# A change to a kernel

A Trainium2 kernel in raw Bass. Each change is traced through the code before it is run; then its result is given, and at the end why.

## The inputs

From the reference program:

~~~python
kernel_name = 'mk_flamingo_gated_d2_seqx_r8_9332f6'
~~~

The reference program's inputs, by name, type and shape:

~~~text
x: float32 [16, 128, 128]
ctx_512: float32 [16, 77, 64]
g_xattn: float32 [2]
g_ffn: float32 [2]
L0_xattn_Wq: float32 [128, 128]
L0_xattn_Wkv: float32 [256, 64]
L0_xattn_Wo: float32 [128, 128]
L0_ffn_gate_w: float32 [128, 8]
L0_ffn_w1: float32 [8, 128, 512]
L0_ffn_w2: float32 [8, 512, 128]
L1_xattn_Wq: float32 [128, 128]
L1_xattn_bq: float32 [128]
L1_xattn_Wk: float32 [64, 128]
L1_xattn_bk: float32 [128]
L1_xattn_Wv: float32 [64, 128]
L1_xattn_bv: float32 [128]
L1_xattn_Wo: float32 [128, 128]
L1_xattn_bo: float32 [128]
L1_ffn_Wr: float32 [8, 128]
L1_ffn_br: float32 [8]
L1_ffn_W1: float32 [8, 512, 128]
L1_ffn_b1: float32 [8, 512]
L1_ffn_W2: float32 [8, 128, 512]
L1_ffn_b2: float32 [8, 128]
L1_ffn_gamma: float32 [128]
L1_ffn_beta: float32 [128]
~~~

## The kernel

This version passes the check below. Parts that the changes do not touch are left out, as marked.

~~~python
from contextlib import ExitStack
import concourse.bass as bass
from concourse import mybir
F32 = mybir.dt.float32
I32 = mybir.dt.int32
U32 = mybir.dt.uint32
BF16 = mybir.dt.bfloat16
ALU = mybir.AluOpType
ACT = mybir.ActivationFunctionType
AX = mybir.AxisListType
P = 128
B = 16
D = 128
T = 128
KL = 77
C = 64
H = 16
HD = D // H
E = 8
F = 512
FC = F // P
EPS = 1e-5
SCALE = HD ** -0.5
NTOK = B * T
NPAIR = 2 * NTOK
REGION = P + NTOK
ROW = D + 2
NT = 39
UN = 4
VW = 18
VB = H * VW
VPAD = 32 - VW
G = 4
DEEP = 9
L_GROUPS = ((0, 2), (2, 6), (6, 10), (10, 14), (14, 16))
class Step:
    def __init__(self, c, i=None):
        self.c, self.i = c, i
    def back(self, n):
        return Step(self.c - n, self.i)
    def at(self, mult, add=0):
        v = self.c * mult + add
        return v if self.i is None else self.i * (UN * mult) + v
    def lap(self, n, mult, add=0):
        v = (self.c // n) * mult + add
        return v if self.i is None else self.i * (UN // n * mult) + v
    def slot(self, n):
        return self.c % n
class Stage:
    def __init__(self, sem, n, every=1, base=0):
        self.sem, self.n, self.every, self.base = sem, n, every, base
    def wait(self, eng, b, k=None):
        v = b.lap(self.every, self.n, self.base + (self.n if k is None else k))
        if not isinstance(v, int) or v > self.base:
            eng.wait_ge(self.sem, v)
class Ring:
    def __init__(self, sems, per, n=0):
        self.sems, self.per = sems, per
        self.done = [per * len(range(r, n, UN)) for r in range(UN)]
    def __getitem__(self, r):
        return self.sems[r]
    def wait(self, eng, b):
        r = b.slot(UN)
        v = b.lap(UN, self.per, self.per + self.done[r])
        if not isinstance(v, int) or v > self.done[r]:
            eng.wait_ge(self.sems[r], v)
def pipeline(eng, n, lead, deep, step):
    trips = (n - lead) // UN
    for s in range(lead):
        step(Step(s))
    with eng.Fori(0, trips) as i:
        for u in range(UN):
            step(Step(lead + u, i))
    for s in range(lead + trips * UN, n + deep):
        step(Step(s))
def build(nc, a, out):
    ctx = ExitStack()
    with ctx:
        def sb(name, shape, dt=F32):
            return ctx.enter_context(nc.sbuf_tensor(name, shape, dt))
        def sem(name):
            return ctx.enter_context(nc.semaphore(name))
# ... lines 83 to 95 left out
        def part(user, p, n, dt=F32):
            words = n if dt == F32 else n // 2
            o = taken[user]
            taken[user] += words
            assert o + words <= 5300
            ap = room[0:p, o:o + words]
            return ap if dt == F32 else ap.bitcast(dt)
# ... lines 103 to 162 left out
        ob = [sb(f"ob{r}", [P, 2, D]) for r in range(UN)]
        obx = wb1[:, :].rearrange("p (k b d) -> p k b d", k=2, b=B)
        mix = wa1[:, 0:B * D].rearrange("p (b d) -> p b d", b=B)
        nrm = wa1[:, B * D:2 * B * D].rearrange("p (b d) -> p b d", b=B)
        res = wa2[:, 0:B * D].rearrange("p (b d) -> p b d", b=B)
        lst = sb("lst", [P, 2, 6])
        lmv = sb("lmv", [P, B, 2])
        lrs = sb("lrs", [P, 4, B])
        ident = sb("ident", [P, P])
        identb = sb("identb", [P, P], BF16)
# ... lines 173 to 212 left out
        bank = [ctx.enter_context(nc.psum_tensor(f"bank{i}", [P, 512], F32)) for i in range(8)]
        xg_dram = nc.dram_tensor("xg_rows", [E * REGION, ROW], F32, kind="Internal").ap()
        o_dram = [nc.dram_tensor(f"o_rows{l}", [NPAIR + NT * P, D], F32, kind="Internal").ap() for l in range(2)]
        ld = {k: sem("ld_" + k) for k in
              ("x0", "x1", "x2", "x3", "ctx", "w0", "g0", "w1", "wa1", "wa2", "wb1", "wb2", "bias")}
        phase = sem("phase")
        const = sem("const")
        own = {e: sem("own_" + e) for e in ("pool", "dve", "act", "pe")}
        told = {k: sem("m_" + k) for k in
                ("ident", "rows", "vz", "consts", "tg", "ctxT", "ctxS", "wT", "w", "perm", "woT", "woS", "late") + tuple(
                    f"{k}{l}" for l in range(2) for k in ("k", "v", "kzd", "kza", "vd", "va", "count", "tiles"))}
        def tell(eng, name):
            eng.sem_inc(told[name], 1)
        def hear(eng, name):
            eng.wait_ge(told[name], 1)
        counts = {e: 0 for e in own}
        def linker(eng, name):
            def link(ins):
                counts[name] += 1
                ins.then_inc(own[name], 1)
                eng.wait_ge(own[name], counts[name])
            return link
        ONE = dict(cmb=2, ln1=2, rs1=3, xn=1, t1=1, c1=1, q=1, qe=1, sc=4, mx=4, mp=2, mt=1, mtc=1, st=4, ex=4,
                   pv=4, od=1, ot=1, rc=2, nt=1, ns=1, wo=1, x2=1,
                   xt=1, xtc=1, id=3, wc=1, m1=1, act=FC, m2=1, oc=1)
        PAIR = dict(f1=4, rs2=2, f2=2, t2=1, c2=1, lg=1, f3=9, ew=1, rk=1, f4=9)
        both = {k: sem(f"s_{k}") for k in ONE | PAIR}
        per_tile = ("xt", "xtc", "id", "wc", "m1", "act", "m2", "oc")
        layers = [
            {k: Stage(both[k], n, 1, l * n * (NT if k in per_tile else 0 if k == "cmb" else B)) for k, n in ONE.items()}
            | {k: Stage(both[k], n, 2, l * n * (B // 2)) for k, n in PAIR.items()}
            for l in range(2)]
        l_row = [sem(f"l_row{g}") for g in range(4)]
        l_sum, l_mv, l_rs = sem("l_sum"), sem("l_mv"), sem("l_rs")
        l_nrm, l_gam, l_res = sem("l_nrm"), sem("l_gam"), sem("l_res")
        l_store, l_bet = sem("l_store"), sem("l_bet")
        def rings(name, per, n):
            sems = [sem(f"{name}{r}") for r in range(UN)]
            return [Ring(sems, per, l * n) for l in range(2)]
        s_xg = rings("s_xg", 16, NT)
        s_os = rings("s_os", 16, NT)
        s_ob = rings("s_ob", 32, B)[0]
        s_sc = [sem(f"s_sc{r}") for r in range(2)]
        SC_LAYER = 64 * B // 4
        block = ctx.enter_context(nc.Block())
        def end_phase(eng):
            eng.drain().then_inc(phase, 1)
        def apart(eng):
            eng.nop(nofuse=True)
        def seq(b):
            return slice(b.c * D, (b.c + 1) * D)
        def live(b):
            return 0 <= b.c < B
        def steps(step):
            for s in range(B + DEEP):
                step(Step(s))
        def by_group(ap, o):
            return ap[:, :].rearrange("p (g r) -> p g r", g=G)[:, :, o:o + G]
        def live_pair(b):
            return b.c % 2 == 1 and live(b)
        def row(v):
            return v.rearrange("(o d) -> o d", o=1)
        LATE = [
# ... lines 276 to 286 left out
        def tile_live(t):
            return t.i is not None or 0 <= t.c < NT
        @block.sync
        def _(sp):
            def load(dst, src, key):
                sp.dma_start(dst, src).then_inc(ld[key], 16)
            load(ctx_nat[:, :, :], a["ctx_512"].rearrange("b k c -> k b c"), "ctx")
            load(wkv_nat[:, :, :], a["L0_xattn_Wkv"].rearrange("(s o) c -> o s c", s=2), "w0")
# ... lines 295 to 303 left out
            def load_rest():
                load(wa1[:, :].rearrange("p (e f) -> p e f", e=E), a["L0_ffn_w1"].rearrange("e d f -> d e f"), "wa1")
                load(wa2[:, :].rearrange("p (e c d) -> p e c d", e=E, c=FC),
                     a["L0_ffn_w2"].rearrange("e (c p) d -> p e c d", p=P), "wa2")
                with nc.allow_non_contiguous_dma(reason="two biases of 128 numbers, reordered"):
                    for dst, src in LATE:
                        load(dst, src, "w1")
                load(wb1[:, :].rearrange("p (e c d) -> p e c d", e=E, c=FC),
                     a["L1_ffn_W1"].rearrange("e (c p) d -> p e c d", p=P), "wb1")
                load(wb2[:, :].rearrange("p (e f) -> p e f", e=E), a["L1_ffn_W2"].rearrange("e d f -> d e f"), "wb2")
            def attention():
                S = layers[1]
                for c in range(B):
                    s = Step(c)
                    S["cmb"].wait(sp, s.back(UN))
                    for k in range(2):
                        sp.dma_start(ob[s.slot(UN)][:, k, :], o_dram[0][k * NTOK + c * T:k * NTOK + (c + 1) * T, :])\
                            .then_inc(s_ob[s.slot(UN)], 16)
            def load_tiles(l):
                S = layers[l]
                hear(sp, f"tiles{l}")
                for r in range(2):
                    sp.wait_ge(s_sc[r], 64 + SC_LAYER * (l + 1))
                row = sp.alloc_register(f"row{l}")
                def tile(t):
                    S["xt"].wait(sp, t.back(UN))
                    apart(sp)
                    S["id"].wait(sp, t.back(UN))
                    apart(sp)
                    sp.reg_load(row, r_row[0:1, bass.ds(t.at(1), 1)])
                    r = sp.snap(row, min_val=0, max_val=E * REGION - P)
                    sp.dma_start(xg[t.slot(UN)][:, :], xg_dram[bass.ds(r, P), :]).then_inc(s_xg[l][t.slot(UN)], 16)
                pipeline(sp, NT, UN, 0, tile)
            load_rest()
            load_tiles(0)
            sp.wait_ge(phase, 8)
            attention()
            hear(sp, "late")
            layers[1]["ex"].wait(sp, Step(B - 1))
            load(b2_rows.rearrange("p (e f) -> p e f", e=E)[:, :, 0:D], a["L1_ffn_b2"].partition_broadcast(P), "bias")
            load_tiles(1)
            sp.wait_ge(phase, 16)
            def pair_rows(k, g):
                return o_dram[1][k * NTOK + 4 * g * T:k * NTOK + 4 * (g + 1) * T, :].rearrange("(b p) d -> p b d", b=4)
            for g in range(4):
                for k in range(2):
                    sp.dma_start(obx[:, k, 4 * g:4 * (g + 1), :], pair_rows(k, g)).then_inc(l_row[g], 16)
            for b in range(0, B, 2):
                sp.wait_ge(l_res, b + 2)
                sp.dma_start(out[b:b + 2].rearrange("b p d -> p b d"), res[:, b:b + 2, :]).then_inc(l_store, 16)
            sp.wait_ge(l_store, 16 * B // 2)
        @block.gpsimd
        def _(pool):
            link = linker(pool, "pool")
            def fill(out_, pattern, base, mult, keep=ALU.not_equal, value=1.0):
                link(pool.affine_select(out=out_, in_=out_, compare_op=keep, fill=value, base=base,
                                        pattern=pattern, channel_multiplier=mult))
            def iota(out_, pattern, base, mult):
                pool.iota(out_, pattern=pattern, base=base, channel_multiplier=mult,
                          allow_small_or_imprecise_dtypes=True).then_inc(own["pool"], 1)
                counts["pool"] += 1
            link(pool.memset(ident[:, :], 0.0))
            fill(ident[:, :], [[-1, P]], 0, 1)
            tell(pool, "ident")
            link(pool.memset(rows[:, :, :], 1.0))
            fill(rows[:, :, :], [[-HD, G], [-32, G]], 0, 1, ALU.is_ge, 0.0)
            fill(rows[:, :, :], [[HD, G], [32, G]], HD - 1, -1, ALU.is_ge, 0.0)
            link(pool.memset(zero_row[:, :], 0.0))
            link(pool.memset(ctxT[C:C + 1, :], 1.0))
            tell(pool, "rows")
            link(pool.memset(v_x[:, :], 0.0))
            for g in range(G):
                link(pool.memset(v_h[:, :, 4 * g:4 * g + 4, 16 + g % 2:17 + g % 2], 1.0))
            tell(pool, "vz")
            link(pool.memset(mhalf[:, :], -0.5))
# ... lines 379 to 382 left out
            one = of_head[:, 6 * G:7 * G]
            link(pool.tensor_tensor(four, pair[:, :, 0, :], pair[:, :, 1, :], ALU.add))
            link(pool.tensor_tensor(two, four[:, 0:2, :], four[:, 2:4, :], ALU.add))
            link(pool.tensor_tensor(one, two[:, 0, :], two[:, 1, :], ALU.add))
            link(pool.tensor_scalar(less[:, :, :], one.unsqueeze(2).to_broadcast([P, G, KL]), -1.0, None, ALU.mult))
            for r in range(2):
                link(pool.memset(mxp[r][:, :], 0.0))
# ... lines 390 to 408 left out
            def rsqrt(stage_, b, out_, tmp, var, exp_):
                apart(pool)
                pool.tensor_scalar(tmp, var, EPS, None, ALU.add).then_inc(stage_.sem, 1)
                stage_.wait(pool, b, 1)
                pool.tensor_tensor(out_, tmp, exp_, ALU.pow).then_inc(stage_.sem, 1)
            def attention(l):
                S = layers[l]
                def scatter(b, j, ks=(0, 1)):
                    at = b.c - 1 + j
                    for k in ks:
                        pool.indirect_dma_start(
                            out=xg_dram, in_=xfa[:, at, :], in_offset=None,
                            out_offset=bass.IndirectOffsetOnAxis(ap=slots[:, at, k:k + 1], axis=0),
                        ).then_inc(s_sc[b.c // 2 % 2], 16)
                def step(s):
# ... lines 424 to 439 left out
                    if live(b2):
                        r = b2.slot(2)
                        hi = by_group(mxp[r], 0)
                        lo = by_group(mxp[r], G)
                        m = mx[r][:, :].rearrange("p (i j) -> p i j", i=G)
                        S["mx"].wait(pool, b2)
                        S["mt"].wait(pool, b2.back(2))
                        pool.tensor_copy(hi, m).then_inc(S["mp"].sem, 1)
                        S["mp"].wait(pool, b2, 1)
                        pool.tensor_tensor(lo, m, hi, ALU.subtract).then_inc(S["mp"].sem, 1)
                    if live_pair(b8):
                        S["f4"].wait(pool, b8, 4)
                        S["f2"].wait(pool, b8)
                        scatter(b8, 0, (0,))
                        if b8.c == B - 1:
                            scatter(b8, 0, (1,))
                            scatter(b8, 1)
                    if live_pair(b9) and b9.c < B - 1:
                        scatter(b9, 0, (1,))
                        scatter(b9, 1)
                return step
            def scatter_tiles(l):
                S = layers[l]
                def tile(t):
                    S["oc"].wait(pool, t)
                    S["id"].wait(pool, t)
                    apart(pool)
                    pool.indirect_dma_start(
                        out=o_dram[l], in_=o_sb[t.slot(UN)][:, :], in_offset=None,
                        out_offset=bass.IndirectOffsetOnAxis(ap=ids[t.slot(UN)][:, :], axis=0),
                    ).then_inc(s_os[l][t.slot(UN)], 16)
                pipeline(pool, NT, UN, 0, tile)
                for r in range(UN):
                    pool.wait_ge(s_os[l][r], s_os[l].done[r] + 16 * len(range(r, NT, UN)))
            for l in range(2):
                steps(attention(l))
                end_phase(pool)
                pool.wait_ge(phase, 4 + 8 * l)
                scatter_tiles(l)
                end_phase(pool)
                pool.wait_ge(phase, 8 + 8 * l)
            def finish(b):
                pool.wait_ge(l_nrm, b + 1)
                pool.tensor_tensor(nrm[:, b, :], nrm[:, b, :], gam[:, :], ALU.mult).then_inc(l_gam, 1)
                pool.wait_ge(l_gam, b + 1)
                pool.tensor_tensor(res[:, b, :], nrm[:, b, :], x[:, b * D:(b + 1) * D], ALU.add).then_inc(l_res, 1)
            pool.wait_ge(l_bet, 1)
            for n, (lo, hi) in enumerate(L_GROUPS):
                eps_, r_, q_, nq = (lrs[:, k, lo:hi] for k in range(4))
                pool.wait_ge(l_mv, hi)
                pool.tensor_scalar(eps_, lmv[:, lo:hi, 1], EPS, None, ALU.add).then_inc(l_rs, 1)
                pool.wait_ge(l_rs, 4 * n + 1)
                pool.tensor_tensor(r_, eps_, mhalf[:, 0:hi - lo], ALU.pow).then_inc(l_rs, 1)
                pool.wait_ge(l_rs, 4 * n + 2)
                pool.tensor_tensor(q_, lmv[:, lo:hi, 0], r_, ALU.mult).then_inc(l_rs, 1)
                pool.wait_ge(l_rs, 4 * n + 3)
                pool.tensor_scalar(nq, q_, -1.0, None, ALU.mult).then_inc(l_rs, 1)
                for b in range(*(L_GROUPS[n - 1] if n else (0, 0))):
                    finish(b)
            for b in range(*L_GROUPS[-1]):
                finish(b)
        @block.tensor
        def _(pe):
            link = linker(pe, "pe")
            def mm(out_, lhsT, rhs, start=True, stop=True):
                return pe.matmul(out_, lhsT, rhs, start=start, stop=stop)
            def tr(out_, in_, n, idn=ident):
                return pe.transpose(out_, in_, idn[0:n, 0:n])
            def set_up(l):
                if l == 0:
                    hear(pe, "ident")
                    pe.wait_ge(ld["w0"], 16 * 3)
                    tr(bank[0][:, 0:P], w_nat[:, 0, :], P)
                    tr(bank[0][0:C, P:2 * P], wkv_nat[:, 0, :], P)
                    link(tr(bank[0][0:C, 2 * P:3 * P], wkv_nat[:, 1, :], P))
                    tell(pe, "wT")
                    pe.wait_ge(ld["ctx"], 16)
                    for b in range(B):
                        ins = tr(bank[2 + b // 6][0:C, b % 6 * KL:(b % 6 + 1) * KL], ctx_nat[:, b, :], KL)
                    link(ins)
                    tell(pe, "ctxT")
                    hear(pe, "w")
                    hear(pe, "rows")
                    hear(pe, "ctxS")
                    k0, v_banks = 5, (2, 3, 4, 0)
                else:
                    pe.wait_ge(ld["w1"], 16 * len(LATE))
                    S = layers[0]
                    S["x2"].wait(pe, Step(B - 1))
# ... lines 529 to 532 left out
                for g in range(3):
                    n = min(6, B - 6 * g) * KL
                    ins = mm(bank[k0 + g][:, 0:n], wk[l][:, :], ctxT[:, 6 * g * KL:6 * g * KL + n])
                link(ins)
# ... lines 537 to 545 left out
            def attention(l):
                S = layers[l]
                def scores_for_max(b, gs):
                    S["qe"].wait(pe, b)
                    if b.c == 0 and 0 in gs:
                        hear(pe, f"kzd{l}")
                        hear(pe, f"kza{l}")
                    for g in gs:
                        S["ex"].wait(pe, b.back(1), g + 1)
                        rows32 = slice(32 * g, 32 * g + 32)
                        mm(bank[g][:, 0:G * KL], q_s[b.slot(2)][rows32, :],
                           kz[rows32, :, b.c * KL:(b.c + 1) * KL]).then_inc(S["sc"].sem, 1)
                def keep_clock(n):
                    for _ in range(n):
                        mm(bank[5][:, 2 * T:4 * T], identb[:, :], wide[:, :])
                def scores(b, js):
                    for j in js:
                        for g in range(G):
                            if j == 0:
                                S["mx"].wait(pe, b, g + 1)
                            rows32 = slice(32 * g, 32 * g + 32)
                            mm(bank[g][0:KL, j * T:(j + 1) * T], kz[rows32, j, b.c * KL:(b.c + 1) * KL],
                               q_s[b.slot(2)][rows32, :], j == 0, False)
                def less_max(b):
                    S["mtc"].wait(pe, b)
                    for j in range(G):
                        for g in range(G):
                            rows32 = slice(32 * g, 32 * g + 32)
                            ins = mm(bank[g][0:KL, j * T:(j + 1) * T], less[rows32, j, :], mxs[rows32, :],
                                     False, j == G - 1)
                            if j == G - 1:
                                ins.then_inc(S["st"].sem, 1)
# ... lines 578 to 590 left out
                def step(s):
# ... lines 592 to 605 left out
                    if live(b3):
                        S["mp"].wait(pe, b3)
                        S["qe"].wait(pe, Step(min(b3.c + 1, B - 1)))
                        tr(bank[4][:, 2 * P:2 * P + T // 2].bitcast(BF16), mxp[b3.slot(2)][:, :], P, identb)\
                            .then_inc(S["mt"].sem, 1)
# ... lines 611 to 624 left out
                    if live(b5):
                        S["ns"].wait(pe, b5)
                        ins = mm(bank[6][:, 3 * P:4 * P], ons[:, :], wo[l][:, :], True, l == 0)
                        if l == 1:
                            ins = mm(bank[6][:, 3 * P:4 * P], one_row[:, :], bo_row[:, :], False, True)
                        ins.then_inc(S["wo"].sem, 1)
                    if live(b1):
# ... lines 632 to 644 left out
                    if live_pair(b7):
                        S["f3"].wait(pe, b7, 8)
                        r0, r1 = bank[7][:, 272:280], bank[7][:, 280:288]
                        mm(r0, tri[:, :], mb[:, 0, :], True, False)
                        mm(r0, onesb[:, :], cum[:, :], False, True)
                        mm(r1, tri[:, :], mb[:, 1, :], True, False)
                        mm(r1, onesb[:, :], mb[:, 0, :], False, False)
                        mm(r1, onesb[:, :], cum[:, :], False, True).then_inc(S["rk"].sem, 1)
                return step
            def experts(l):
                S = layers[l]
                e_reg = [pe.alloc_register(f"expert{l}_{k}") for k in range(UN)]
                def load_expert(t):
                    apart(pe)
                    pe.reg_load(e_reg[t.slot(UN)], r_exp[0:1, bass.ds(t.at(1), 1)])
                def expert_of(t):
                    return pe.snap(e_reg[t.slot(UN)], min_val=0, max_val=(E - 1) * F)
                def step(s):
                    t1, t2 = s.back(1), s.back(2)
                    if tile_live(s):
                        s_xg[l].wait(pe, s)
                        S["xtc"].wait(pe, s.back(1))
                        tr(bank[0][:, 0:P], xg[s.slot(UN)][:, 0:D], P).then_inc(S["xt"].sem, 1)
                        load_expert(s)
                    if tile_live(t1):
                        S["xtc"].wait(pe, t1)
                        S["act"].wait(pe, t1.back(2))
                        bk = bank[1 + t1.slot(2)]
                        S["wc"].wait(pe, t1)
                        for c in range(FC):
                            ins = mm(bk[:, c * P:(c + 1) * P], w1s[t1.slot(2)][:, c * P:(c + 1) * P],
                                     xgT[t1.slot(2)][:, :])
                        ins.then_inc(S["m1"].sem, 1)
                    if tile_live(t2):
                        S["oc"].wait(pe, t2.back(2))
                        bk, e2 = bank[5 + t2.slot(2)], expert_of(t2)
                        for c in range(FC):
                            S["act"].wait(pe, t2, c + 1)
                            ins = mm(bk[:, 0:D], hidT[t2.slot(2)][:, c * P:(c + 1) * P],
                                     wa2[:, bass.ds(e2 + c * D, D)], c == 0, c == FC - 1)
                        ins.then_inc(S["m2"].sem, 1)
                return step
            set_up(0)
            hear(pe, "woS")
            hear(pe, "consts")
            pe.wait_ge(ld["g0"], 16 * 3)
            for l in range(2):
                S = layers[l]
                steps(attention(l))
                S["f4"].wait(pe, Step(B - 1), 6)
                link(mm(bank[7][:, 0:E], onesb[:, :], cum[:, :]))
                tell(pe, f"count{l}")
                if l == 0:
                    set_up(1)
                    pe.wait_ge(ld["wa1"], 16)
                    pe.wait_ge(ld["wa2"], 16)
                else:
                    pe.wait_ge(ld["wb1"], 16)
                    pe.wait_ge(ld["wb2"], 16)
                    for g in range(2 * E):
                        src = (wb1 if g < E else wb2)[:, g % E * F:(g % E + 1) * F]
                        if g >= 4:
                            pe.wait_ge(w_copied, g - 3)
                        for c in range(FC):
                            ins = tr(bank[g % 4][:, c * P:(c + 1) * P], src[:, c * P:(c + 1) * P], P)
                        ins.then_inc(w_turned, 1)
                end_phase(pe)
                pe.wait_ge(phase, 4 + 8 * l)
                pipeline(pe, NT, 8, 2, experts(l))
                end_phase(pe)
                pe.wait_ge(phase, 8 + 8 * l)
        @block.scalar
        def _(act):
            link = linker(act, "act")
            def copy(out_, in_):
                return act.activation(out_, in_, ACT.Copy)
            def heads(l, c, g, src):
                return copy(v_h[:, 4 * c:4 * c + 4, G * g:G * g + G, HD * (g % 2):HD * (g % 2) + HD],
                            src.rearrange("p (b g j d) -> p g b j d", b=4, g=G, j=G)[:, g])
            def set_up(l):
                if l == 0:
                    hear(act, "ctxT")
                    for g in range(3):
                        n = min(6, B - 6 * g) * KL
                        link(copy(ctxT[0:C, 6 * g * KL:6 * g * KL + n], bank[2 + g][0:C, 0:n]))
                    tell(act, "ctxS")
                    hear(act, "perm")
                    act.wait_ge(ld["g0"], 16 * 3)
                    link(act.activation(tg[:, :], g_in[:, :], ACT.Tanh))
                    tell(act, "tg")
                    chunks, k0, v_banks = (1,), 5, (2, 3, 4, 0)
                else:
                    chunks, k0, v_banks = (0, 1, 2), 0, (3, 4, 5, 6)
                hear(act, f"k{l}")
                for g in chunks:
                    n = min(6, B - 6 * g) * KL
                    for j in range(G):
                        link(act.activation(kz[:, j, 6 * g * KL:6 * g * KL + n], bank[k0 + g][:, 0:n], ACT.Identity,
# ... lines 743 to 759 left out
            def attention(l):
                S = layers[l]
                def exps(b, g):
                    S["st"].wait(act, b, g + 1)
                    S["pv"].wait(act, b.back(2), g + 1)
                    act.activation(probs[b.slot(2)][g][:, :], bank[g][0:KL, :], ACT.Exp).then_inc(S["ex"].sem, 1)
# ... lines 766 to 813 left out
            def experts(l):
                S = layers[l]
                func = ACT.Gelu_apprx_tanh if l == 0 else ACT.Relu
                c_reg = [act.alloc_register(f"column{l}_{k}") for k in range(UN)]
                def step(s):
                    if tile_live(s):
                        S["xt"].wait(act, s)
                        S["m1"].wait(act, s.back(2))
                        copy(xgT[s.slot(2)][:, :], bank[0][:, 0:P]).then_inc(S["xtc"].sem, 1)
                    t = s.back(1)
                    if tile_live(t):
                        S["m1"].wait(act, t)
                        S["m2"].wait(act, t.back(2))
                        bk, hid = bank[1 + t.slot(2)], hidT[t.slot(2)]
                        if l == 0:
                            act.activation(hid[:, :], bk[:, :], func).then_inc(S["act"].sem, FC)
                        else:
                            act.reg_load(c_reg[t.slot(UN)], r_col[0:1, bass.ds(t.at(1), 1)])
                            e4 = act.snap(c_reg[t.slot(UN)], min_val=0, max_val=(E - 1) * FC)
                            for c in range(FC):
                                act.activation(hid[:, c * P:(c + 1) * P], bk[:, c * P:(c + 1) * P], func,
                                               bias=b1_cols[:, bass.ds(e4 + c, 1)]).then_inc(S["act"].sem, 1)
                return step
            set_up(0)
            hear(act, "consts")
            for l in range(2):
                if l == 1:
                    hear(act, "late")
                steps(attention(l))
                if l == 0:
                    set_up(1)
                else:
                    for g in range(2 * E):
                        act.wait_ge(w_turned, g + 1)
                        dst = (wa1 if g < E else wa2)[:, g % E * F:(g % E + 1) * F]
                        copy(dst, bank[g % 4][:, :]).then_inc(w_copied, 1)
                end_phase(act)
                act.wait_ge(phase, 4 + 8 * l)
                pipeline(act, NT, 8, 1, experts(l))
                end_phase(act)
                act.wait_ge(phase, 8 + 8 * l)
            for n, (lo, hi) in enumerate(L_GROUPS):
                act.wait_ge(l_rs, 4 * n + 4)
                for b in range(lo, hi):
                    act.activation(nrm[:, b, :], mix[:, b, :], ACT.Identity, scale=lrs[:, 1, b:b + 1],
                                   bias=lrs[:, 3, b:b + 1]).then_inc(l_nrm, 1)
        @block.vector
        def _(_dve):
            dve = nc.vector
            link = linker(dve, "dve")
            def bc3(ap, n):
                return ap.unsqueeze(1).to_broadcast([P, n, ap.shape[1]])
            def inner(ap, n):
                return ap.unsqueeze(2).to_broadcast([P, ap.shape[1], n])
            def order_heads(dst, src):
                for k in range(2):
                    link(dve.tensor_copy(dst.rearrange("p (k i c d) -> p k c i d", k=2, i=4, c=2)[:, k],
                                         src.rearrange("p (k c i d) -> p k c i d", k=2, i=4, c=2)[:, k]))
            def heads(c, g, src):
                return dve.tensor_copy(v_h[:, 4 * c:4 * c + 4, G * g:G * g + G, HD * (g % 2):HD * (g % 2) + HD],
                                       src.rearrange("p (b g j d) -> p g b j d", b=4, g=G, j=G)[:, g])
            def set_up(l):
                if l == 0:
                    link(dve.memset(wk[0][C:C + 1, :], 0.0))
                    link(dve.memset(wv[0][C:C + 1, :], 0.0))
                    hear(dve, "wT")
                    link(dve.tensor_copy(wk[0][0:C, :], bank[0][0:C, P:2 * P]))
                    link(dve.tensor_copy(wq[0][:, :], bank[0][:, 0:P]))
                    link(dve.tensor_copy(wv[0][0:C, :], bank[0][0:C, 2 * P:3 * P]))
# ... lines 883 to 889 left out
                    for g in (0, 2):
                        n = min(6, B - 6 * g) * KL
                        for j in range(G):
                            link(dve.tensor_scalar(kz[:, j, 6 * g * KL:6 * g * KL + n], bank[5 + g][:, 0:n],
                                                   mask[:, j:j + 1], None, ALU.mult))
                    tell(dve, "kzd0")
                    v_banks = (2, 3, 4, 0)
# ... lines 897 to 905 left out
            def late():
                link(dve.tensor_scalar(bqs[:, :], bq[:, :], SCALE, None, ALU.mult))
                link(dve.tensor_scalar(gam[:, :], gam[:, :], tg[:, 3:4], None, ALU.mult))
                link(dve.tensor_scalar(bet[:, :], bet[:, :], tg[:, 3:4], None, ALU.mult))
                tell(dve, "late")
            def norm_stats(stage_, b, src, st_, mv_, k0):
                apart(dve)
                dve.bn_stats(st_, src).then_inc(stage_.sem, 1)
                stage_.wait(dve, b, k0 + 1)
                apart(dve)
                dve.bn_aggr(mv_, st_).then_inc(stage_.sem, 1)
            def attention(l):
                S = layers[l]
                def step(s):
                    b2, b5, b7, b8 = (s.back(n) for n in (2, 5, 7, 8))
                    if live(s):
                        if l == 1:
                            cm = S["cmb"]
                            s_ob.wait(dve, s)
                            for k in range(2):
                                if k:
                                    cm.wait(dve, s, 1)
                                dve.scalar_tensor_tensor(x[:, seq(s)], ob[s.slot(UN)][:, k, :],
                                                         w01g[:, 2 * s.c + k:2 * s.c + k + 1], x[:, seq(s)],
                                                         ALU.mult, ALU.add).then_inc(cm.sem, 1)
                            cm.wait(dve, s, 2)
                        elif s.c % 4 == 0:
# ... lines 933 to 945 left out
                    if live_pair(b8):
                        f4, c = S["f4"], b8.c
                        S["rk"].wait(dve, b8)
                        dve.tensor_tensor(rk[:, :, :], bank[7][:, 272:288].rearrange("p (j e) -> p j e", j=2),
                                          bc3(regoff[:, :], 2), ALU.add).then_inc(f4.sem, 1)
                        f4.wait(dve, b8, 1)
                        dve.tensor_tensor(pick[:, :, :].rearrange("p (j k) e -> p k j e", k=2),
# ... lines 953 to 956 left out
                        with nc.allow_low_precision(reason="row numbers, exact in float32 and int32"):
                            dve.tensor_reduce(slots[:, c - 1:c + 1, :].rearrange("p j k -> p (j k)"), pick[:, :, :],
                                              AX.X, ALU.add).then_inc(f4.sem, 1)
                        dve.tensor_copy(xfa[:, c - 1:c + 1, D + 1], ei[:, :, 0]).then_inc(f4.sem, 1)
                        dve.tensor_tensor(cum[:, :], cum[:, :], mb[:, 0, :], ALU.add).then_inc(f4.sem, 1)
                        f4.wait(dve, b8, 5)
                        dve.tensor_tensor(cum[:, :], cum[:, :], mb[:, 1, :], ALU.add).then_inc(f4.sem, 1)
                        S["ew"].wait(dve, b8)
                        dve.tensor_scalar(gden[:, :], gexp[:, :], 1.0, None, ALU.add).then_inc(f4.sem, 1)
                        f4.wait(dve, b8, 7)
                        wv_ = w01[:, 2 * (c - 1):2 * (c + 1)].rearrange("p (j k) -> p j k", j=2)
# ... lines 968 to 970 left out
                    if live_pair(b7):
# ... lines 972 to 977 left out
                        else:
                            dve.tensor_tensor(lg[:, :, :], raw, bc3(br[:, :], 2), ALU.add).then_inc(f3.sem, 1)
                        f3.wait(dve, b7, 1)
                        for j in range(2):
# ... lines 982 to 992 left out
                        ohv = oh[:, :, :].rearrange("p (j k) e -> p j k e", k=2)
                        dve.tensor_tensor(mb[:, :, :], ohv[:, :, 0, :], ohv[:, :, 1, :], ALU.add).then_inc(f3.sem, 1)
                        dve.tensor_tensor(gap[:, :], top[:, :, 1], top[:, :, 0], ALU.subtract).then_inc(f3.sem, 1)
                    def maxima(gs):
                        r = b2.slot(2)
                        S["mp"].wait(dve, b2.back(2))
                        for g in gs:
                            S["sc"].wait(dve, b2, g + 1)
                            dve.tensor_reduce(mx[r][:, G * g:G * g + G],
                                              bank[g][:, 0:G * KL].rearrange("p (j k) -> p j k", j=G),
                                              AX.X, ALU.max).then_inc(S["mx"].sem, 1)
                    if live(b2):
                        maxima((0, 1))
                    if live(b5):
                        S["wo"].wait(dve, b5)
                        dve.scalar_tensor_tensor(x[:, seq(b5)], bank[6][:, 3 * P:4 * P], tg[:, l:l + 1], x[:, seq(b5)],
                                                 ALU.mult, ALU.add).then_inc(S["x2"].sem, 1)
                    if live(b2):
                        maxima((2, 3))
# ... lines 1012 to 1021 left out
            def route(l):
                tt, ts = dve.tensor_tensor, dve.tensor_scalar
                def total(out_, in_):
                    link(dve.tensor_reduce(out_, in_, AX.X, ALU.add))
                hear(dve, f"count{l}")
                link(dve.tensor_copy(nE[:, :], bank[7][:, 0:E]))
# ... lines 1028 to 1039 left out
                link(tt(t_j[:, :], iotat[:, :], t_f[:, :], ALU.subtract))
                link(ts(t_j[:, :], t_j[:, :], float(P), None, ALU.mult))
                link(ts(t_n[:, :], t_n[:, :], float(-P), None, ALU.add))
                link(tt(t_rel[:, :], t_j[:, :], t_n[:, :], ALU.min))
                link(ts(t_ec[:, :], t_e[:, :], float(E - 1), None, ALU.min))
                link(dve.scalar_tensor_tensor(t_row[:, :], t_ec[:, :], float(REGION), t_rel[:, :], ALU.mult, ALU.add))
                link(ts(r_row[:, :], t_row[:, :], float(P), None, ALU.add))
                link(ts(r_exp[:, :], t_ec[:, :], float(F), None, ALU.mult))
                link(dve.scalar_tensor_tensor(t_valid[:, :], t_rel[:, :], iotap[:, :], t_j[:, :], ALU.add, ALU.is_ge))
                link(tt(t_alt[:, :], t_valid[:, :], altbase[:, :], ALU.mult))
                link(tt(t_alt[:, :], altbase[:, :], t_alt[:, :], ALU.subtract))
                tell(dve, f"tiles{l}")
                if l == 1:
                    link(ts(r_col[:, :], t_ec[:, :], float(FC), None, ALU.mult))
            def experts(l):
                S = layers[l]
                w_reg = [dve.alloc_register(f"w_expert{l}_{k}") for k in range(UN)]
                def step(s):
                    if tile_live(s):
                        dve.reg_load(w_reg[s.slot(UN)], r_exp[0:1, bass.ds(s.at(1), 1)])
                        e = dve.snap(w_reg[s.slot(UN)], min_val=0, max_val=(E - 1) * F)
                        S["m1"].wait(dve, s.back(2))
                        apart(dve)
                        dve.tensor_copy(w1s[s.slot(2)][:, :], wa1[:, bass.ds(e, F)]).then_inc(S["wc"].sem, 1)
                    t = s.back(1)
                    if tile_live(t):
                        r, idt = t.slot(UN), S["id"]
                        s_xg[l].wait(dve, t)
                        b = t.back(UN)
                        s_os[l].wait(dve, b)
                        one = bass.ds(t.at(1), 1)
                        dve.tensor_scalar(idf[:, 0:1], xg[r][:, D + 1:D + 2], t_e[:, one], float(NTOK),
                                          ALU.not_equal, ALU.mult).then_inc(idt.sem, 1)
                        idt.wait(dve, t, 1)
                        dve.tensor_tensor(idf[:, 1:2], idf[:, 0:1], xg[r][:, D:D + 1], ALU.add).then_inc(idt.sem, 1)
                        idt.wait(dve, t, 2)
                        dve.tensor_scalar(ids[r][:, :], idf[:, 1:2], t_valid[:, one], t_alt[:, one],
                                          ALU.mult, ALU.add).then_inc(idt.sem, 1)
                    t = s.back(2)
                    if tile_live(t):
                        S["m2"].wait(dve, t)
                        b = t.back(UN)
                        s_os[l].wait(dve, b)
                        o, src = o_sb[t.slot(UN)][:, :], bank[5 + t.slot(2)][:, 0:D]
                        if l == 0:
                            ins = dve.tensor_copy(o, src)
                        else:
                            e = dve.snap(w_reg[t.slot(UN)], min_val=0, max_val=(E - 1) * F)
                            ins = dve.tensor_tensor(o, src, b2_rows[:, bass.ds(e, D)], ALU.add)
                        ins.then_inc(S["oc"].sem, 1)
                return step
            set_up(0)
            hear(dve, "consts")
            hear(dve, "tg")
            for l in range(2):
                link(dve.memset(cum[:, :], 0.0))
                if l == 1:
                    link(dve.tensor_scalar(w01g[:, :], w01[:, :], tg[:, 2:3], None, ALU.mult))
                steps(attention(l))
                S = layers[l]
                S["f4"].wait(dve, Step(B - 1))
                S["x2"].wait(dve, Step(B - 1))
                route(l)
                if l == 0:
                    set_up(1)
                end_phase(dve)
                dve.wait_ge(phase, 4 + 8 * l)
                if l == 1:
                    dve.wait_ge(ld["bias"], 16)
                pipeline(dve, NT, 8, 2, experts(l))
                end_phase(dve)
                if l == 0:
                    dve.wait_ge(ld["w1"], 16 * len(LATE))
                    late()
                else:
                    xv = x[:, :].rearrange("p (b d) -> p b d", b=B)
                    link(dve.tensor_tensor(xv, xv, bet[:, :].unsqueeze(1).to_broadcast([P, B, D]), ALU.add))
                    dve.sem_inc(l_bet, 1)
                dve.wait_ge(phase, 8 + 8 * l)
            for b in range(B + 1):
                if b < B:
                    dve.wait_ge(l_row[b // 4], 32)
                    dve.scalar_tensor_tensor(mix[:, b, :], obx[:, 0, b, :], w01[:, 2 * b:2 * b + 1],
                                             xfa[:, b, 0:D], ALU.mult, ALU.add).then_inc(l_sum, 1)
                if b >= 1:
                    dve.wait_ge(l_sum, 3 * b)
                    dve.bn_aggr(lmv[:, b - 1, :], lst[:, (b - 1) % 2, :]).then_inc(l_mv, 1)
                if b < B:
                    dve.wait_ge(l_sum, 3 * b + 1)
                    dve.scalar_tensor_tensor(mix[:, b, :], obx[:, 1, b, :], w01[:, 2 * b + 1:2 * b + 2],
                                             mix[:, b, :], ALU.mult, ALU.add).then_inc(l_sum, 1)
                    dve.wait_ge(l_sum, 3 * b + 2)
                    dve.bn_stats(lst[:, b % 2, :], mix[:, b, :]).then_inc(l_sum, 1)
NAMES = ["x", "ctx_512", "g_xattn", "g_ffn", "L0_xattn_Wq", "L0_xattn_Wkv", "L0_xattn_Wo", "L0_ffn_gate_w", "L0_ffn_w1",
         "L0_ffn_w2", "L1_xattn_Wq", "L1_xattn_bq", "L1_xattn_Wk", "L1_xattn_bk", "L1_xattn_Wv", "L1_xattn_bv",
         "L1_xattn_Wo", "L1_xattn_bo", "L1_ffn_Wr", "L1_ffn_br", "L1_ffn_W1", "L1_ffn_b1", "L1_ffn_W2", "L1_ffn_b2",
         "L1_ffn_gamma", "L1_ffn_beta"]
def kernel(**inputs):
    import numpy as _np
    import concourse.bacc as _bacc
    from concourse import mybir as _mybir
    from concourse.bass_utils import run_bass_kernel_spmd as _run
    nc = _bacc.Bacc("TRN2", target_bir_lowering=False, num_devices=1)
    arrays, args = {}, {}
    for name in NAMES:
        v = _np.ascontiguousarray(inputs[name])
        arrays[f"in_{name}"] = v
        args[name] = nc.dram_tensor(f"in_{name}", v.shape, _mybir.dt.from_np(v.dtype), kind="ExternalInput").ap()
    out = nc.dram_tensor("out_0", (B, T, D), _mybir.dt.float32, kind="ExternalOutput").ap()
    build(nc, args, out)
    r = _run(nc, [arrays], core_ids=[0])
    return r.results[0]["out_0"]
~~~

## The check

Each version is built for the chip and then run in the instruction-level simulator with its race detector on. The run must end, and the outputs must be finite and agree with the reference within bounds. A version can fail by a data race, a semaphore race, a deadlock, NaN or inf, wrong values, a read of memory that it has not written, or a refusal by the build. The simulator fills memory that was never written with NaN and refuses most reads of bytes that still belong to an earlier tile.

## Change 1, to the kernel above

~~~diff
--- before.py
+++ after.py
@@ -33,6 +33,8 @@
 G = 4
 DEEP = 9
 L_GROUPS = ((0, 2), (2, 6), (6, 10), (10, 14), (14, 16))
+L_LOADS = ((0, 2), (2, 4), (4, 8), (8, 12), (12, 16))
+L_ADDS = (2, 5, 7, 10, 13, 14, 15)
 class Step:
     def __init__(self, c, i=None):
         self.c, self.i = c, i
@@ -242,8 +244,9 @@
             {k: Stage(both[k], n, 1, l * n * (NT if k in per_tile else 0 if k == "cmb" else B)) for k, n in ONE.items()}
             | {k: Stage(both[k], n, 2, l * n * (B // 2)) for k, n in PAIR.items()}
             for l in range(2)]
-        l_row = [sem(f"l_row{g}") for g in range(4)]
+        l_row = [sem(f"l_row{g}") for g in range(len(L_LOADS))]
         l_sum, l_mv, l_rs = sem("l_sum"), sem("l_mv"), sem("l_rs")
+        l_nq, l_add = sem("l_nq"), sem("l_add")
         l_nrm, l_gam, l_res = sem("l_nrm"), sem("l_gam"), sem("l_res")
         l_store, l_bet = sem("l_store"), sem("l_bet")
         def rings(name, per, n):
@@ -342,14 +345,19 @@
             layers[1]["ex"].wait(sp, Step(B - 1))
             load(b2_rows.rearrange("p (e f) -> p e f", e=E)[:, :, 0:D], a["L1_ffn_b2"].partition_broadcast(P), "bias")
             load_tiles(1)
-            sp.wait_ge(phase, 16)
-            def pair_rows(k, g):
-                return o_dram[1][k * NTOK + 4 * g * T:k * NTOK + 4 * (g + 1) * T, :].rearrange("(b p) d -> p b d", b=4)
-            for g in range(4):
+            for r in range(UN):
+                sp.wait_ge(s_os[1][r], s_os[1].done[r] + 16 * len(range(r, NT, UN)))
+            def pair_rows(k, lo, hi):
+                return o_dram[1][k * NTOK + lo * T:k * NTOK + hi * T, :].rearrange("(b p) d -> p b d", p=P)
+            for g, (lo, hi) in enumerate(L_LOADS):
                 for k in range(2):
-                    sp.dma_start(obx[:, k, 4 * g:4 * (g + 1), :], pair_rows(k, g)).then_inc(l_row[g], 16)
+                    sp.dma_start(obx[:, k, lo:hi, :], pair_rows(k, lo, hi)).then_inc(l_row[g], 16)
             for b in range(0, B, 2):
-                sp.wait_ge(l_res, b + 2)
+                by_dve = len([c for c in L_ADDS if c < b + 2])
+                if b + 2 > by_dve:
+                    sp.wait_ge(l_res, b + 2 - by_dve)
+                if by_dve:
+                    sp.wait_ge(l_add, by_dve)
                 sp.dma_start(out[b:b + 2].rearrange("b p d -> p b d"), res[:, b:b + 2, :]).then_inc(l_store, 16)
             sp.wait_ge(l_store, 16 * B // 2)
         @block.gpsimd
@@ -476,24 +484,22 @@
                 end_phase(pool)
                 pool.wait_ge(phase, 4 + 8 * l)
                 scatter_tiles(l)
-                end_phase(pool)
-                pool.wait_ge(phase, 8 + 8 * l)
+                if l == 0:
+                    end_phase(pool)
+                    pool.wait_ge(phase, 8)
             def finish(b):
                 pool.wait_ge(l_nrm, b + 1)
                 pool.tensor_tensor(nrm[:, b, :], nrm[:, b, :], gam[:, :], ALU.mult).then_inc(l_gam, 1)
-                pool.wait_ge(l_gam, b + 1)
-                pool.tensor_tensor(res[:, b, :], nrm[:, b, :], x[:, b * D:(b + 1) * D], ALU.add).then_inc(l_res, 1)
+                if b not in L_ADDS:
+                    pool.wait_ge(l_gam, b + 1)
+                    pool.tensor_tensor(res[:, b, :], nrm[:, b, :], x[:, b * D:(b + 1) * D], ALU.add).then_inc(l_res, 1)
             pool.wait_ge(l_bet, 1)
             for n, (lo, hi) in enumerate(L_GROUPS):
-                eps_, r_, q_, nq = (lrs[:, k, lo:hi] for k in range(4))
+                eps_, r_ = (lrs[:, k, lo:hi] for k in range(2))
                 pool.wait_ge(l_mv, hi)
                 pool.tensor_scalar(eps_, lmv[:, lo:hi, 1], EPS, None, ALU.add).then_inc(l_rs, 1)
-                pool.wait_ge(l_rs, 4 * n + 1)
+                pool.wait_ge(l_rs, 2 * n + 1)
                 pool.tensor_tensor(r_, eps_, mhalf[:, 0:hi - lo], ALU.pow).then_inc(l_rs, 1)
-                pool.wait_ge(l_rs, 4 * n + 2)
-                pool.tensor_tensor(q_, lmv[:, lo:hi, 0], r_, ALU.mult).then_inc(l_rs, 1)
-                pool.wait_ge(l_rs, 4 * n + 3)
-                pool.tensor_scalar(nq, q_, -1.0, None, ALU.mult).then_inc(l_rs, 1)
                 for b in range(*(L_GROUPS[n - 1] if n else (0, 0))):
                     finish(b)
             for b in range(*L_GROUPS[-1]):
@@ -711,8 +717,9 @@
                 end_phase(pe)
                 pe.wait_ge(phase, 4 + 8 * l)
                 pipeline(pe, NT, 8, 2, experts(l))
-                end_phase(pe)
-                pe.wait_ge(phase, 8 + 8 * l)
+                if l == 0:
+                    end_phase(pe)
+                    pe.wait_ge(phase, 8)
         @block.scalar
         def _(act):
             link = linker(act, "act")
@@ -850,10 +857,11 @@
                 end_phase(act)
                 act.wait_ge(phase, 4 + 8 * l)
                 pipeline(act, NT, 8, 1, experts(l))
-                end_phase(act)
-                act.wait_ge(phase, 8 + 8 * l)
+                if l == 0:
+                    end_phase(act)
+                    act.wait_ge(phase, 8)
             for n, (lo, hi) in enumerate(L_GROUPS):
-                act.wait_ge(l_rs, 4 * n + 4)
+                act.wait_ge(l_nq, n + 1)
                 for b in range(lo, hi):
                     act.activation(nrm[:, b, :], mix[:, b, :], ACT.Identity, scale=lrs[:, 1, b:b + 1],
                                    bias=lrs[:, 3, b:b + 1]).then_inc(l_nrm, 1)
@@ -1107,18 +1115,26 @@
                 if l == 1:
                     dve.wait_ge(ld["bias"], 16)
                 pipeline(dve, NT, 8, 2, experts(l))
-                end_phase(dve)
-                if l == 0:
+                if l == 0:
+                    end_phase(dve)
                     dve.wait_ge(ld["w1"], 16 * len(LATE))
                     late()
+                    dve.wait_ge(phase, 8)
                 else:
                     xv = x[:, :].rearrange("p (b d) -> p b d", b=B)
                     link(dve.tensor_tensor(xv, xv, bet[:, :].unsqueeze(1).to_broadcast([P, B, D]), ALU.add))
                     dve.sem_inc(l_bet, 1)
-                dve.wait_ge(phase, 8 + 8 * l)
+            def shift(n):
+                lo, hi = L_GROUPS[n]
+                dve.wait_ge(l_rs, 2 * n + 2)
+                dve.scalar_tensor_tensor(lrs[:, 3, lo:hi], lmv[:, lo:hi, 0], -1.0, lrs[:, 1, lo:hi],
+                                         ALU.mult, ALU.mult).then_inc(l_nq, 1)
+            def add(b):
+                dve.wait_ge(l_gam, b + 1)
+                dve.tensor_tensor(res[:, b, :], nrm[:, b, :], x[:, b * D:(b + 1) * D], ALU.add).then_inc(l_add, 1)
             for b in range(B + 1):
                 if b < B:
-                    dve.wait_ge(l_row[b // 4], 32)
+                    dve.wait_ge(l_row[[b < hi for lo, hi in L_LOADS].index(True)], 32)
                     dve.scalar_tensor_tensor(mix[:, b, :], obx[:, 0, b, :], w01[:, 2 * b:2 * b + 1],
                                              xfa[:, b, 0:D], ALU.mult, ALU.add).then_inc(l_sum, 1)
                 if b >= 1:
@@ -1130,6 +1146,13 @@
                                              mix[:, b, :], ALU.mult, ALU.add).then_inc(l_sum, 1)
                     dve.wait_ge(l_sum, 3 * b + 2)
                     dve.bn_stats(lst[:, b % 2, :], mix[:, b, :]).then_inc(l_sum, 1)
+                for n, (lo, hi) in enumerate(L_GROUPS):
+                    if b == min(hi + 1, B):
+                        shift(n)
+                for c in L_ADDS:
+                    hi = [h for l_, h in L_GROUPS if c < h][0]
+                    if b == min(hi + 3 + c % 2, B):
+                        add(c)
 NAMES = ["x", "ctx_512", "g_xattn", "g_ffn", "L0_xattn_Wq", "L0_xattn_Wkv", "L0_xattn_Wo", "L0_ffn_gate_w", "L0_ffn_w1",
          "L0_ffn_w2", "L1_xattn_Wq", "L1_xattn_bq", "L1_xattn_Wk", "L1_xattn_bk", "L1_xattn_Wv", "L1_xattn_bv",
          "L1_xattn_Wo", "L1_xattn_bo", "L1_ffn_Wr", "L1_ffn_br", "L1_ffn_W1", "L1_ffn_b1", "L1_ffn_W2", "L1_ffn_b2",
~~~

### Trace

1. The hunks in order.
 - Constants: `L_LOADS` has five ranges, `L_ADDS` has seven tiles.
 - Semaphores: `l_row` grows from 4 to 5; `l_nq` and `l_add` are new.
 - SP: `phase` 16 is replaced by waits on `s_os[1][r]`; the `obx` loads are regrouped; output stores wait on `l_res` and `l_add`.
 - Pool: the layer-1 `end_phase` and phase wait go; `finish` skips the add for tiles in `L_ADDS`; the two ops on `q_` and `nq` go, so `l_rs` counts 2 per group.
 - PE and ACT: the layer-1 end barrier goes; ACT waits on `l_nq`.
 - DVE: the layer-1 barrier goes; `shift(n)` writes `lrs[:, 3]`, `add(b)` writes `res`; both are placed inside the `b` loop.

2. SP entry. `Ring.done` for l = 1 is 16 × 10 = 160 for r = 0..2 and 144 for r = 3, since NT = 39. The new wait asks for 320, 320, 320 and 288, which are the totals over both layers. The Trainium skill's DMA page says that the full increment means the data has landed, so every row of `o_dram[1]` is in place before the reads. Does `obx`, which lies in `wb1`, overwrite something in use? PE's last reads of `wb1` are the transposes before `end_phase(pe)`; Pool passes `phase` 12 only after that drain, and the scatters follow. Ordered.

3. `pair_rows(k, lo, hi)` takes (hi − lo)·128 rows, rearranged with p = 128, giving [128, hi − lo, 128], which matches `obx[:, k, lo:hi, :]`. The ranges 0-2, 2-4, 4-8, 8-12, 12-16 cover 16 tiles. The DVE index `[b < hi ...].index(True)` gives 0 for b = 1, 1 for b = 2, 2 for b = 7, 4 for b = 15. Each semaphore gets 2 × 16 = 32, which is what is awaited. Closed.

4. Do early writes into `wa1` and `wa2` meet the experts? `mix` and `nrm` lie in `wa1`, `res` in `wa2`. The first `mix` write waits for `l_row[0]`, which comes after all scatters. Each scatter waits for `oc`, each `oc` for `m2`, each `m2` for `act`, that for `m1`, and that for `wc`. So the copies out of `wa1` and the matmuls reading `wa2` are complete. ACT's `nrm` writes sit behind DVE's `l_nq`, and `res` writes behind `l_gam`. No barrier is missing here.

5. `x` gets `bet` on DVE through `link`, which waits for completion; Pool waits for `l_bet` 1. DVE's own `add` reads `x` after that `link`. `late()` still runs in layer 0 before `dve.wait_ge(phase, 8)`. Closed.

6. `shift(n)`: `scalar_tensor_tensor` computes (mean · −1) · r, all fp32 SBUF operands of shape [128, hi − lo]. It is the old `nq`. It waits for `l_rs` 2n + 2, so `r_` is complete, and Pool had waited for `l_mv` hi, so the `lmv` write is complete as well. ACT reads `lrs[:, 1]` and `lrs[:, 3]` after `l_nq` n + 1, which covers both. Values agree.

7. Output stores. For b = 0: `by_dve` = 0, wait `l_res` 2 (tiles 0 and 1). For b = 2: `by_dve` = 1, wait `l_res` 3 (tiles 0, 1, 3) and `l_add` 1 (tile 2). For b = 14: `by_dve` = 7, wait `l_res` 9 and `l_add` 7. Pool's adds go in tile order, and DVE's order is 2, 5, 7, 10, 13, 14, 15. The counts fit.

8. Can every wait in the DVE loop be met where it now stands? Placement of `shift`: `min(hi + 1, B)` gives b = 3, 7, 11, 15, 16. In iteration b, `bn_aggr` handles tile b − 1, so at its end `l_mv` will be b. `shift(0)` at b = 3: Pool needed `l_mv` 2, already issued at b = 2. `shift(1)` at b = 7: Pool needs `l_mv` 6, and before that, in iteration n = 1, no finish of an unshifted group. Met. ACT then normalises tiles 2 to 5 after `l_nq` 2.

9. Placement of `add`: for c = 2, `hi = [h for l_, h in L_GROUPS if c < h][0]` is 6, and `min(6 + 3 + 0, 16)` is 9. So at the end of iteration b = 9 DVE executes `dve.wait_ge(l_gam, 3)`.

10. Who brings `l_gam` to 3? Only Pool's `finish(2)`. Pool's loop by hand:
 - n = 0: wait `l_mv` 2, two `l_rs` ops, nothing finished.
 - n = 1: wait `l_mv` 6, two ops, then `finish(0)`, `finish(1)`; `l_gam` = 2.
 - n = 2: `pool.wait_ge(l_mv, 10)` comes first, then two ops, and only then `finish(2)` to `finish(5)`.
 So `l_gam` 3 needs `l_mv` 10.

11. Who brings `l_mv` to 10? The tenth `bn_aggr`, for tile 9, issued by DVE in iteration b = 10 under `if b >= 1`. At the end of b = 9 the last aggregation was tile 8, so `l_mv` = 9. DVE sits in `add(2)` ahead of b = 10 in its own stream. The waits form a cycle: DVE waits for `l_gam` 3 while holding 2; Pool waits for `l_mv` 10 while holding 9.

12. Could an off-by-one undo this? Iteration b = 0 has no aggregation, b = 1 gives `l_mv` 1, b = 9 gives `l_mv` 9. `l_mv` and `l_gam` have no other incrementer, and neither `shift` nor ACT touches them. The order inside the iteration is also fixed: `add` is at the bottom of b = 9. The cycle does not depend on timing.

13. The other adds, for completeness. c = 5: hi = 6, b = 6 + 3 + 1 = 10, where `l_mv` has reached 10, so it would be satisfiable. c = 7: hi = 10, b = 14, and Pool's n = 3 needs `l_mv` 14, present at b = 14. c = 10: min(17, 16) = 16. c = 13: hi = 14, min(18, 16) = 16. c = 14 and 15: b = 16, after `shift(4)`, which precedes them in the same iteration. Only the even tile of group 1 is placed one iteration too early.

14. What the stall leaves: SP has stored tiles 0 and 1 and waits for `l_res` 3; ACT waits for `l_nq` 3; nothing can move. No access before b = 9 was found unordered in steps 2 to 6, and no operand was found illegal.

15. Weighing. The barrier removals hold, through the `s_os` and `oc` chains, and the new counts agree. The `add(2)` placement at b = 9 makes a certain cycle between DVE and Pool on every schedule, so a deadlock is forecast, met before any wrong output could be compared.

Verdict before the run: it deadlocks (chance of passing: 2 in 100).

### Result

The version deadlocked.

~~~text
DeadlockException: Deadlock detected!
simulate(): machine quiescent with 39 timeline(s) still parked — deadlock:
  core 0 I-10766: parked on SemWait { wait: SyncWait { sync_type: semaphore, id: 200, ant_name: Some("l_gam"), wait_mode: sem_ge_imm, wait_value: Some(3), wait_reg: None }, receive_overhead_ns: 7 }
  core 0 I-10843: parked on SemWait { wait: SyncWait { sync_type: semaphore, id: 97, ant_name: Some("barrier_Pool_Activation_PE_DVE_SP_release"), wait_mode: sem_ge_imm, wait_value: Some(1), wait_reg: None }, receive_overhead_ns: 12 }
[cut]
~~~

## Trying a fix

Steps 9 to 12 already found this fault. The message's I-10766, parked on `l_gam` with wait_value 3, is the wait of `add(2)` at b = 9; the barrier release line (I-10843) is another timeline held up, and the message is cut after it.

~~~diff
--- before.py
+++ after.py
@@ -1152,5 +1152,5 @@
                 for c in L_ADDS:
                     hi = [h for l_, h in L_GROUPS if c < h][0]
-                    if b == min(hi + 3 + c % 2, B):
+                    if b == min(hi + 4, B):
                         add(c)
 NAMES = ["x", "ctx_512", "g_xattn", "g_ffn", "L0_xattn_Wq", "L0_xattn_Wkv", "L0_xattn_Wo", "L0_ffn_gate_w", "L0_ffn_w1",
~~~

`add(2)` moves to the end of b = 10, after the tenth `bn_aggr`, so Pool passes `l_mv` 10 and reaches `finish(2)`. Tiles 5 and 7 stay at b = 10 and b = 14, and the rest at b = 16, in the order that the `l_add` counts assume. No space or count changes. What remains is a race behind the stall, in the adds, the stores or the dropped barriers; the chains through `s_os`, `l_row`, `l_nq` and `l_gam` appear to cover them. Chance of passing: 90 in 100.

The patched version passed the check.

The run confirms that the cycle is gone, and the simulator found no race or wrong value behind it; the patched version was not run on a chip. The patch cures the fault: `hi + 4` shifts only tile 2, from b = 9 to b = 10, and all seven adds stay on DVE. Another place to mend is Pool's loop, where `finish(2)` stands behind `pool.wait_ge(l_mv, hi)`.

## Why change 1 failed

The rule, from the code: a wait must not stand ahead of an instruction of its own stream that the awaited increment depends on. In the kernel before the change Pool did every add, and DVE's final loop waited on nothing from Pool.

A chip would hang too. The Trainium skill's page on debugging hangs names an unsatisfiable set of semaphore waits as a cause, and the skill's PSUM page says that the VectorE queue is strict FIFO. The chip was not run.

The trace in hindsight. The forecast was right. Steps 9 to 12 decided it, and they hold. The patched version differs from the failing one only in the placement of `add(2)`, so the simulator also accepts the `s_os` waits, the removed layer-1 barriers and the store counts that steps 2 to 7 closed. It does not settle these for a chip.

To carry over. When work that waits on another engine is placed inside a loop that also feeds that engine, find the pass in which the other engine raises the awaited count, and check that every increment which the other engine needs up to and in that pass, and which the waiting stream supplies, directly or through a third engine, is issued earlier in the waiting stream; test each element of the schedule, since here only tile 2 failed.
